# A change to a kernel

A Trainium2 kernel in raw Bass. Each change is traced through the code before it is run; then its result is given, and at the end why.

## The inputs

From the reference program:

~~~python
kernel_name = 'mk_adj_resnorm_d4_adj_r2_0cf339'
~~~

The reference program's inputs, by name, type and shape:

~~~text
x: float32 [32, 256, 128]
adj: float32 [256, 256]
L0_gnn_W1: float32 [256, 128]
L0_gnn_b1: float32 [256]
L0_gnn_g1: float32 [256]
L0_gnn_be1: float32 [256]
L0_gnn_W2: float32 [128, 256]
L0_gnn_b2: float32 [128]
L0_gnn_g2: float32 [128]
L0_gnn_be2: float32 [128]
L1_gnn_W_lin: float32 [128, 128]
L1_gnn_W_val: float32 [128, 128]
L1_gnn_a: float32 [4, 32]
L1_gnn_W_out: float32 [128, 128]
L1_gnn_src: int32 [256]
L1_gnn_dst: int32 [256]
L2_gnn_W1: float32 [128, 256]
L2_gnn_W2: float32 [256, 512]
L2_gnn_W3: float32 [512, 128]
L3_gnn_W: float32 [128, 128]
L3_gnn_a: float32 [256, 1]
~~~

## The kernel

This version passes the check below. Parts that the changes do not touch are left out, as marked.

~~~python
from contextlib import ExitStack
import concourse.bass as bass
from concourse import mybir
F32 = mybir.dt.float32
F32R = mybir.dt.float32r
I32 = mybir.dt.int32
ALU = mybir.AluOpType
ACT = mybir.ActivationFunctionType
AX_X = mybir.AxisListType.X
P = 128
B, N, D = 32, 256, 128
T = N // P
E = 256
ET = E // P
# ... lines 15 to 18 left out
GA, GB = H2A // P, H2B // P
Q = B // 2
IT = Q // 2
W = 2 * N
# ... lines 23 to 27 left out
def build(nc, x, adj, adj_t, w1_t, w2_t, bn_cols, wv_t, wq_t, a_head, wo_t, src,
          dst, edge_cols, l2w1, l2w2, l2w3, l3w, l3a, l3w_t, out):
    ctx = ExitStack()
    with ctx:
        def sb(name, shape, dt=F32, scope=ctx):
            return scope.enter_context(nc.sbuf_tensor(name, shape, dt))
        def sem(name):
            return ctx.enter_context(nc.semaphore(name))
        def hilo(name, shape, scope=ctx):
            return sb(name + "_hi", shape, F32R, scope), sb(name + "_lo", shape, F32R, scope)
        psum = ctx.enter_context(nc.psum_tensor("psum", [P, 8, 512], F32))
        def bank(k, n=1):
            return psum[:, k:k + n, :]
        def gathered_bank(s):
            return bank(2 + 2 * s, 2)
        def in_turn(*makers):
            made = []
            for k, make in enumerate(makers):
                scope = ctx if k == len(makers) - 1 else ExitStack()
                made.append(make(scope))
                if scope is not ctx:
                    scope.close()
            return made
# ... lines 51 to 86 left out
        xn = keep_x[:].rearrange("p q (t j d) -> p q t j d", t=T, j=2)
        oraw = keep_x
        s_adj, s_small, s_edge, s_wts = sem("in_adj"), sem("in_small"), sem("in_edge"), sem("in_weights")
        pz = sem("constants")
        dc, pc = sem("setup_chain_vector"), sem("setup_chain_pool")
# ... lines 92 to 102 left out
        ob = sb("ob", [P, 2, T, 2, D], scope=scope_o)
# ... lines 104 to 113 left out
        def wait_apart(eng, own, signal, value):
            if not isinstance(value, int):
                value = eng.snap(value)
            eng.wait_ge(own, 1)
            eng.wait_ge(signal, value)
# ... lines 119 to 121 left out
        class LayerNorm:
            def __init__(self, tag):
                names = ("added", "stats", "mean", "var", "rstd", "done")
                self.added, self.stats, self.mean, self.var, self.rstd, self.done = (sem(f"ln{tag}_{k}") for k in names)
                self.st = sb(f"ln{tag}_st", [P, 2, 4, 6])
# ... lines 127 to 133 stand in the diff
                for k in range(4):
                    i = dve.bn_stats(ln.st[:, s, k, :], y(s, k // 2, k % 2))
            i.then_inc(ln.stats, 2)
            wait_apart(dve, dc, ln.stats, 2 * p + 2)
            for s in range(2):
                for k in range(4):
                    i = dve.bn_aggr(ln.ag[:, s, k, :], ln.st[:, s, k, :])
# ... lines 141 to 152 stand in the diff
                           ACT.Sqrt, bias=eps[:]).then_inc(ln.var, 1)
        def ln_rstd(dve, p, ln):
            dve.wait_ge(ln.var, p + 1)
            dve.reciprocal(ln.r[:], ln.v[:]).then_inc(ln.rstd, 1)
        def ln_apply(dve, y, dst_of, p, s, ln):
            dve.wait_ge(ln.rstd, p + 1)
# ... lines 159 to 164 stand in the diff
            pe.matmul(o, lhs[0], rhs[1], start=False, stop=False)
            return pe.matmul(o, lhs[1], rhs[0], start=False, stop=stop)
        bnt_ready, t1_done = sem("bnt_ready"), sem("t1_done")
        x1_hi, x1_lo = sem("x1_hi"), sem("x1_lo")
        g_done, g_out, e_done = sem("g_done"), sem("g_out"), sem("e_done")
        z_done, z_ready, l_ready = sem("z_done"), sem("z_ready"), sem("l_ready")
        ve_done, ve_out = sem("ve_done"), sem("ve_out")
        x_in2 = [sem("x_again0"), sem("x_again1")]
        sm = sem("softmax_chain")
        sm_exp, sm_t1, sm_t2 = sem("softmax_exp"), sem("scores_turned"), sem("attn_turned")
        wv_ready, wv_hi_ok, wv_lo_ok, y1_done, y1_out, o1_done = sem("wv_ready"), sem("wv_hi_ok"), sem("wv_lo_ok"), sem("y1_done"), sem("y1_out"), sem("o1_done")
# ... lines 176 to 179 left out
        h2_done, h2_out = sem("h2_done"), sem("h2_out")
# ... lines 181 to 183 left out
        s2_done, s1_out, tm_done, m_step = sem("s2_done"), sem("s1_out"), sem("tm_done"), sem("m_step")
        zt_ready, lk_ready, ex_ready = sem("zt_ready"), sem("lk_ready"), sem("ex_ready")
        exr_done, ext_hi_ok, ext_lo_ok = sem("ex_turned"), sem("ext_hi_ok"), sem("ext_lo_ok")
# ... lines 187 to 192 stand in the diff
                               lambda c: hilo("pt", [P, 2, W], c), lambda c: hilo("s3", [P, 2, T, 2, D], c))
        x3_lo, l1 = in_turn(lambda c: sb("x3_lo", [P, 2, T, 2, D], F32R, c), lambda c: sb("l1", [P, 2, W], scope=c))
        setup1 = ExitStack()
        edge_i = sb("edge_i", [P, 2, E], I32, scope=setup1)
# ... lines 197 to 206 left out
        y1t = sb("y1t", [P, 2, W], scope=late1)
        ext_hi = sb("ext_hi", [P, 2, 2, 2, N], F32R, late1)
        axt = sb("axt", [P, 2, W], scope=late1)
# ... lines 210 to 216 stand in the diff
        ssrc = sb("ssrc", [P, T, E], scope=setup2)
        sdst = sb("sdst", [P, T, E], scope=setup2)
        prod = sb("prod", [P, T, E], scope=setup2)
        diff = sb("diff", [P, 2, E], scope=setup2)
        sq = sb("sq", [P, T, N], scope=setup2)
        adj_dst = sb("adj_dst", [P, T, E], scope=setup2)
# ... lines 223 to 229 stand in the diff
        rank = sb("rank", [P, ET])
        sorted_col = sb("sorted_col", [P, ET])
        dinv = sb("dinv", [P, T])
        root = sb("root", [P, T])
        soft = sb("soft", [P, 2, 4, N])
        m3 = sb("m3", [P, 2, 4])
        s1c = sb("s1c", [P, 2, 4])
        zm = sb("zm", [P, 3, 2, 4])
        rs = sb("rs", [P, 2, 4])
        ri = sb("ri", [P, 2, 4])
        scope0 = ExitStack()
        hraw = sb("hraw", [P, H0 // P, Q, W], scope=scope0)
        scope0.close()
        vall = sb("vall", [P, ET, B, D])
# ... lines 244 to 249 left out
        HALF = P // 2
        SM_STEPS, SM_EXP, SM_RESULT = 10, 5, 9
        block = ctx.enter_context(nc.Block())
        @block.sync
        def _(sp):
            sp.dma_start(adj_sb, adj.rearrange("(t p) m -> p t m", p=P)).then_inc(s_adj, 16)
            sp.dma_start(adjt_sb, adj_t.rearrange("(t p) m -> p t m", p=P)).then_inc(s_adj, 16)
            def load_x(s, q, to):
                sp.dma_start(xin[:, s, 0, :, :], x_nat[:, 0, bass.ds(2 * q, 2), :]).then_inc(to[s], 16)
                sp.dma_start(xin[:, s, 1, :, :], x_nat[:, 1, bass.ds(2 * q, 2), :]).then_inc(to[s], 16)
# ... lines 260 to 272 left out
            sp.wait_ge(x0_lo, Q)
            load_x(0, 0, x_in2)
            load_x(1, 1, x_in2)
            with sp.Fori(1, IT) as p:
                for s in range(2):
                    sp.wait_ge(ln0.added, 2 * p + s - 1)
                    load_x(s, 2 * p + s, x_in2)
            with sp.Fori(0, IT) as p:
                for s in range(2):
                    sp.wait_ge(ln3.done, 2 * p + s + 1)
                    for t in range(T):
                        sp.dma_start(out_nat[:, t, bass.ds(4 * p + 2 * s, 2), :], ob[:, s, t, :, :]).then_inc(stored[s], 16)
# ... lines 285 to 287 left out
        def _(pool):
# ... lines 289 to 343 left out
            pool.tensor_tensor(wgt[1][:], sq[:], wgt[0][:], ALU.subtract).then_inc(wgt_ready, 1)
# ... lines 345 to 353 left out
            pool.tensor_tensor(diff[:, 0, 1:E], sorted_bc[:, 0, 1:E], sorted_bc[:, 0, 0:E - 1], ALU.subtract)
            link(pool.tensor_tensor(diff[:, 1, 0:E - 1], sorted_bc[:, 0, 1:E], sorted_bc[:, 0, 0:E - 1], ALU.subtract))
            link(pool.tensor_scalar(same[:], diff[:], 0.0, None, ALU.is_equal))
            pool.tensor_scalar(reset[:], same[:], 1.0, BIG, ALU.subtract, ALU.mult)
# ... lines 358 to 379 stand in the diff
                v = vall[:, :, bass.ds(2 * q, 2), :].rearrange("p t j (h c) -> p t (j h) c", c=DH)
                w = wv[:, s].rearrange("p t j (h c) -> p t (j h) c", c=DH)
                for t in range(ET):
                    a = attn_t[:, t, bass.ds(2 * HEADS * q, 2 * HEADS)].unsqueeze(2).broadcast_to([P, 2 * HEADS, DH])
                    i = pool.tensor_tensor(w[:, t], v[:, t], a, ALU.mult)
                i.then_inc(wv_ready, 1)
            def split_x(p, s, first):
                q = 2 * p + s
                pool.wait_ge(ln1.done, q + 1)
                if not first:
                    pool.wait_ge(pt_done, q - 1)
                pool.tensor_copy(xs[0][:, s], xn[:, q]).then_inc(xs_hi, 1)
                wait_apart(pool, pz, xs_hi, q + 1)
                pool.tensor_tensor(xs[1][:, s], xn[:, q], xs[0][:, s], ALU.subtract).then_inc(xs_lo, 1)
            def take_x3(p, first):
                for s in range(2):
                    q = 2 * p + s
                    pool.wait_ge(ln2.done, q + 1)
                    if not first:
                        pool.wait_ge(t3_done, q - 1)
                    pool.tensor_copy(x3[:, s], xn[:, q]).then_inc(x3_ready, 1)
            def split_x3(p, first):
                for s in range(2):
                    q = 2 * p + s
                    if not first:
                        wait_apart(pool, pz, ax_done, q - 1)
                    pool.tensor_copy(x3_hi[:, s], xn[:, q]).then_inc(x3_hi_ok, 1)
                    wait_apart(pool, pz, x3_hi_ok, q + 1)
                    pool.tensor_tensor(x3_lo[:, s], xn[:, q], x3_hi[:, s], ALU.subtract).then_inc(x3_lo_ok, 1)
            def step(p, two_ahead=True, ahead=True, behind=True, two_behind=True):
                if two_ahead:
                    for s in range(2):
                        weigh(s, 2 * (p + 2) + s, False)
                if behind:
                    ln_power(pool, p - 1, ln2)
                if ahead:
                    ln_power(pool, p + 1, ln1)
                if behind:
                    take_x3(p - 1, not two_behind)
                if ahead:
                    split_x(p + 1, 0, False)
                if two_behind:
                    ln_power(pool, p - 2, ln3)
                if ahead:
                    split_x(p + 1, 1, False)
                if behind:
                    split_x3(p - 1, not two_behind)
            pool.wait_ge(ve_out, Q // 2)
# ... lines 428 to 449 left out
        def _(dve):
# ... lines 451 to 491 left out
            def agg_low(p):
                for s in range(2):
                    dve.wait_ge(agg_hi, 2 * p + s + 1)
                    dve.tensor_tensor(aggt[1][:, s, :], bank(s)[:, 0, :], aggt[0][:, s, :], ALU.subtract).then_inc(agg_lo, 1)
            def h_stats(p):
                for s in range(2):
                    q = 2 * p + s
                    wait_apart(dve, dc, h_out, q + 1)
# ... lines 500 to 505 left out
            dve.tensor_reduce(rank[:], less[:], AX_X, ALU.add).then_inc(ranks_ready, 1)
# ... lines 507 to 514 left out
            dve.wait_ge(h_stat, Q)
# ... lines 516 to 520 left out
            def coefficients(ks, stats, bias, gamma, beta, turn):
                mean, rstd, scale, shift = (bco[:, c, ks] for c in range(4))
# ... lines 523 to 535 left out
            with dve.Fori(0, IT) as p:
                for s in range(2):
                    q = 2 * p + s
                    dve.wait_ge(o_done, q + 1)
                    dve.tensor_copy(oraw[:, q, :], bank(s)[:, 0, :]).then_inc(o_out, 1)
                    wait_apart(dve, dc, o_out, q + 1)
                    dve.bn_stats(bst2[:, q, :], oraw[:, q, :]).then_inc(o_stat, 1)
# ... lines 543 to 550 stand in the diff
                ln_stats(dve, row(p), p, ln)
                ln_var_eps(dve, p, ln)
            def apply(p, ln):
                for s in range(2):
                    ln_apply(dve, row(p), lambda t, j: row(p)(s, t, j), p, s, ln)
            def sum0(p):
                for s in range(2):
                    q = 2 * p + s
                    dve.wait_ge(t1_done, q + 1)
                    dve.wait_ge(x_in2[s], 32 * (p + 1))
                    dve.tensor_tensor(xn[:, q], bank(s)[:, 0, :].rearrange("p (t j d) -> p t j d", t=T, j=2),
                                      xin[:, s], ALU.add).then_inc(ln0.added, 1)
            def leaky(p):
                for s in range(2):
# ... lines 565 to 572 stand in the diff
                ins.then_inc(sm, 1)
                dve.wait_ge(sm, ss[0])
            score, fwd, top, expo = (sc[0:HALF, k, :] for k in range(4))
            rev = slice(None, None, -1)
            def take_scores(half):
                dve.wait_ge(e_done, (half + 1) * Q // 2)
                sm_link(dve.tensor_copy(esb[:, half], bank(7)[:, 0, 0:2 * P].rearrange(
                    "p (t c) -> p t c", t=ET)[:, :, half * HALF:(half + 1) * HALF]))
            def maxima(half):
                dve.wait_ge(sm_t1, half + 1)
                dve.wait_ge(log_ready, 1)
                sm_link(dve.tensor_tensor(score, bank(6)[0:HALF, 0, 0:E], log_a[0:HALF], ALU.add))
                sm_link(dve.tensor_tensor_scan(fwd, reset[0:HALF, 0, :], score, -BIG, ALU.add, ALU.max))
                sm_link(dve.tensor_tensor_scan(top[:, rev], reset[0:HALF, 1, rev], fwd[:, rev], -BIG, ALU.add, ALU.max))
                sm_link(dve.tensor_tensor(score, score, top, ALU.subtract))
            def normalize(half):
                dve.wait_ge(sm_exp, half + 1)
                sm_link(dve.tensor_tensor_scan(fwd, same[0:HALF, 0, :], expo, 0.0, ALU.mult, ALU.add))
                sm_link(dve.tensor_tensor_scan(top[:, rev], reset[0:HALF, 1, rev], fwd[:, rev], -BIG, ALU.add, ALU.max))
                sm_link(dve.reciprocal(fwd, top))
                sm_link(dve.tensor_tensor(score, expo, fwd, ALU.mult))
            def take_attention(half):
# ... lines 595 to 621 stand in the diff
                dve.tensor_tensor(wv_lo[:, s], wv[:, s], wv_hi[:, s], ALU.subtract).then_inc(wv_lo_ok, 1)
            def both_low(p):
                for s in range(2):
                    weighted_low(p, s)
            both_low(0)
            leaky(IT - 1)
            def add(p, s, done, psum_bank, ln):
                q = 2 * p + s
                dve.wait_ge(done, q + 1)
                dve.tensor_tensor(xn[:, q], bank(psum_bank)[:, 0, :].rearrange("p (t j d) -> p t j d", t=T, j=2), xn[:, q],
                                  ALU.add).then_inc(ln.added, 1)
            def pt_low(p, s):
                dve.wait_ge(pt_hi, 2 * p + s + 1)
                dve.tensor_tensor(pt[1][:, s, :], bank(4 + s)[:, 0, :], pt[0][:, s, :], ALU.subtract).then_inc(pt_lo, 1)
            def h1_low(p, s):
                dve.wait_ge(h1_hi, 2 * p + s + 1)
                dve.scalar_tensor_tensor(out=h1[1][:, s].rearrange("p j t f -> p (j t f)"),
                                         in0=bank(2 * s, 2).rearrange("p k c -> p (k c)"), scalar=0.0,
                                         in1=h1[0][:, s].rearrange("p j t f -> p (j t f)"),
                                         op0=ALU.max, op1=ALU.subtract).then_inc(h1_lo, 1)
            def qt_low(p, s):
                dve.wait_ge(qt_hi, 2 * p + s + 1)
                dve.tensor_tensor(qt[1][:, s], bank(2 * s, 2), qt[0][:, s], ALU.subtract).then_inc(qt_lo, 1)
            def s3_low(p, s):
                dve.wait_ge(s3_hi, 2 * p + s + 1)
                dve.tensor_tensor(s3[1][:, s], bank(s)[:, 0, :].rearrange("p (t j d) -> p t j d", t=T, j=2),
                                  s3[0][:, s], ALU.subtract).then_inc(s3_lo, 1)
            def scores3(p):
# ... lines 650 to 660 left out
                dve.tensor_tensor(zm[:, 0], m3[:], s1c[:], ALU.add).then_inc(m_step, 1)
                dve.wait_ge(m_step, 3 * p + 1)
                dve.scalar_tensor_tensor(out=zm[:, 1], in0=zm[:, 0], scalar=SLOPE, in1=zm[:, 0],
                                         op0=ALU.mult, op1=ALU.max).then_inc(m_step, 1)
                dve.wait_ge(m_step, 3 * p + 2)
                dve.tensor_scalar(zm[:, 2], zm[:, 1], -1.0, None, ALU.mult).then_inc(m_step, 1)
            def leaky3(p):
                for s in range(2):
                    dve.wait_ge(zt_ready, 2 * p + s + 1)
                    z = soft[:, s].rearrange("p k n -> p (k n)")
                    dve.scalar_tensor_tensor(out=z, in0=z, scalar=SLOPE, in1=z, op0=ALU.mult, op1=ALU.max).then_inc(lk_ready, 1)
            def turned_low(p, slots=(0, 1)):
                for s in slots:
                    dve.wait_ge(ext_hi_ok, 2 * p + s + 1)
                    dve.tensor_tensor(ext_lo[:, s].rearrange("p j t n -> p (j t n)"),
                                      bank(2 * s, 2).rearrange("p k c -> p (k c)"),
                                      ext_hi[:, s].rearrange("p j t n -> p (j t n)"), ALU.subtract).then_inc(ext_lo_ok, 1)
            def weights3(p, first):
                if not first:
                    dve.wait_ge(ln3.added, 2 * p)
                dve.wait_ge(ex_ready, 2 * p + 2)
                dve.reciprocal(ri[:], rs[:]).then_inc(r_step, 1)
            def sum3(p, first):
                dve.wait_ge(r_step, p + 1)
                for s in range(2):
# ... lines 686 to 689 left out
                    for t in range(T):
                        for j in range(2):
                            k = 2 * t + j
                            i = dve.scalar_tensor_tensor(
# ... lines 694 to 712 stand in the diff
                if behind:
                    variance(p - 1, ln2, not two_behind)
                if two_behind:
# ... lines 716 to 723 left out
                if two_behind:
                    sum3(p - 2, layer2_first(p))
                    ln_stats(dve, last_sum, p - 2, ln3)
                    ln_var_eps(dve, p - 2, ln3)
# ... lines 728 to 733 stand in the diff
                    leaky3(p - 1)
                for s in range(2):
                    add(p, s, o2_done, 2 + s, ln2)
            def norm3(p):
                for s in range(2):
# ... lines 739 to 754 stand in the diff
            step(IT - 2, two_ahead=False)
            step(IT - 1, two_ahead=False, ahead=False)
            variance(IT - 1, ln2, False)
# ... lines 758 to 774 left out
        def _(act):
            def x0_high(p):
                for s in range(2):
                    act.wait_ge(x_in[s], 32 * (p + 1))
                    act.activation(x0[0][:, s], xin[:, s], ACT.Copy).then_inc(x0_hi, 1)
            def agg_high(p):
                for s in range(2):
                    act.wait_ge(agg_done, 2 * p + s + 1)
                    act.activation(aggt[0][:, s, :], bank(s)[:, 0, :], ACT.Copy).then_inc(agg_hi, 1)
            def h_raw(p):
                for s in range(2):
                    q = 2 * p + s
                    act.wait_ge(h_done, q + 1)
                    act.activation(hraw[:, :, q, :], bank(2 + 2 * s, 2), ACT.Copy).then_inc(h_out, 1)
            act.wait_ge(deg_done, 1)
            act.activation(root_bc[:], bank(0)[:, 0, 0:N], ACT.Sqrt)
            act.activation(root[:], bank(1)[:, 0, 0:T], ACT.Sqrt).then_inc(deg_root, 1)
# ... lines 792 to 801 left out
            act.activation(sorted_col[:], bank(7)[:, 0, 0:ET], ACT.Copy).then_inc(sorted_out, 1)
            def bn_sqrt(ks, turn):
                act.wait_ge(bn_var, turn)
                act.activation(bco[:, 1, ks], bagg[:, ks, 1], ACT.Sqrt, bias=eps[:]).then_inc(bn_root, 1)
# ... lines 806 to 812 left out
            act.activation(adj_dst[:], bank(6)[:, 0, :].rearrange("p (t e) -> p t e", t=T), ACT.Copy).then_inc(adj_dst_out, 1)
            bn_sqrt(slice(2, 3), 2)
            act.wait_ge(bn2_ready, 1)
            def bn_out(p, first):
                for s in range(2):
                    q = 2 * p + s
                    if not first:
                        act.wait_ge(t1_done, q - 1)
                    act.activation(bnt[:, s, :], oraw[:, q, :], ACT.Identity, bias=bco[:, 3, 2:3], scale=bco[:, 2, 2:3]).then_inc(bnt_ready, 1)
            def gathered(p):
# ... lines 823 to 836 stand in the diff
            act.wait_ge(a_edge_done, 1)
            act.activation(log_a[:], bank(6)[:, 0, 0:E], ACT.Ln, bias=log_eps[:]).then_inc(log_ready, 1)
            def softmax_exp(half):
                act.wait_ge(sm, half * SM_STEPS + SM_EXP)
                act.activation(sc[0:HALF, 3, :], sc[0:HALF, 0, :], ACT.Exp).then_inc(sm_exp, 1)
            def weighted_high(p, s, first):
                act.wait_ge(wv_ready, 2 * p + s + 1)
                if not first:
                    act.wait_ge(y1_done, 2 * p + s - 1)
                act.activation(wv_hi[:, s], wv[:, s], ACT.Copy).then_inc(wv_hi_ok, 1)
# ... lines 847 to 869 stand in the diff
            def h1_high(p, s):
                act.wait_ge(h1_done, 2 * p + s + 1)
                act.activation(h1[0][:, s].rearrange("p j t f -> p (j t f)"), bank(2 * s, 2).rearrange("p k c -> p (k c)"),
                               ACT.Relu).then_inc(h1_hi, 1)
            def qt_high(p, s):
                act.wait_ge(qt_done, 2 * p + s + 1)
                act.activation(qt[0][:, s], bank(2 * s, 2), ACT.Copy).then_inc(qt_hi, 1)
            def h2_relu(p, s, g):
                act.wait_ge(h2_done, GB * (2 * p + s) + g + 1)
                act.activation(h2[:, s, g, :], bank(4 + g)[:, 0, :], ACT.Relu).then_inc(h2_out, 1)
            def s3_high(p, s):
                act.wait_ge(s3_done, 2 * p + s + 1)
                act.activation(s3[0][:, s], bank(s)[:, 0, :].rearrange("p (t j d) -> p t j d", t=T, j=2),
                               ACT.Copy).then_inc(s3_hi, 1)
            def turned3(p):
                for s in range(2):
                    act.wait_ge(t3_done, 2 * p + s + 1)
                    act.activation(xt3[:, s, :], bank(4 + s)[:, 0, :], ACT.Copy).then_inc(xt3_out, 1)
# ... lines 888 to 901 left out
            def turned_exps(p, s):
                act.wait_ge(exr_done, 2 * p + s + 1)
                act.activation(ext_hi[:, s].rearrange("p j t n -> p (j t n)"),
                               bank(2 * s, 2).rearrange("p k c -> p (k c)"), ACT.Copy).then_inc(ext_hi_ok, 1)
            def attended(p, s):
                act.wait_ge(ax_done, 2 * p + s + 1)
                act.activation(axt[:, s, :], bank(2 * s)[:, 0, :], ACT.Copy).then_inc(ax_out, 1)
            def step(p, two_ahead=True, ahead=True, behind=True, two_behind=True):
                for s in range(2):
                    pt_high(p, s)
                for s in range(2):
                    if two_behind:
                        exps(p - 2, s)
                    if ahead:
                        y1_turned(p + 1, s, 6 + s)
                    h1_high(p, s)
                for s in range(2):
                    qt_high(p, s)
                if two_ahead:
                    for s in range(2):
                        weighted_high(p + 2, s, False)
                for s in range(2):
                    if two_behind:
                        turned_exps(p - 2, s)
                    for g in range(2):
                        h2_relu(p, 0, 2 * s + g)
                for s in range(2):
                    h2_relu(p, 1, s)
                    if two_behind:
                        attended(p - 2, s)
                for g in range(2, GB):
                    h2_relu(p, 1, g)
                s3_high(p, 0)
                if behind:
                    turned3(p - 1)
                s3_high(p, 1)
# ... lines 938 to 943 stand in the diff
            step(IT - 2, two_ahead=False)
            step(IT - 1, two_ahead=False, ahead=False)
            for p in (IT - 2, IT - 1):
# ... lines 947 to 956 left out
        def _(pe):
# ... lines 958 to 1018 left out
            def turn_out(p, first):
                for s in range(2):
                    q = 2 * p + s
                    pe.wait_ge(bnt_ready, q + 1)
                    if not first:
                        pe.wait_ge(ln0.added, q - 1)
                    for t in range(T):
                        for j in range(2):
                            k = 2 * t + j
                            i = pe.transpose(bank(s)[:, 0, k * P:(k + 1) * P], bnt[:, s, j * N + t * P:j * N + (t + 1) * P], ident[:])
                    i.then_inc(t1_done, 1)
            def gather(p, first):
                for s in range(2):
                    q = 2 * p + s
                    pe.wait_ge(x1_lo, q + 1)
                    if not first:
                        pe.wait_ge(z_ready, q - 1)
                        pe.wait_ge(ve_out, q - 1)
                    for j in range(2):
                        for n, (t, h) in enumerate((t, h) for t in range(T) for h in range(2)):
                            i = pe.matmul(gathered_bank(s)[:, j, :], x1s[h][:, s, t, j, :],
                                          sel[:, t].rearrange("p k e -> p (k e)"), start=(n == 0), stop=(n == 3))
                    i.then_inc(g_done, 1)
            def project(p):
                for s in range(2):
                    pe.wait_ge(g_out, 2 * p + s + 1)
                    pe.matmul(bank(2 + 2 * s)[:, 0, :], wvq[:, 1, :], g1[:, s, :, 0, :], start=True, stop=True).then_inc(z_done, 1)
                    for e in range(ET):
                        for j in range(2):
                            k = 2 * e + j
                            i = pe.matmul(bank(3 + 2 * s)[:, 0, k * D:(k + 1) * D], g1[:, s, j, 1, e * P:(e + 1) * P],
                                          wvq[:, 0, :], start=True, stop=True)
                    i.then_inc(ve_done, 1)
            def score(p):
                for s in range(2):
                    q = 2 * p + s
                    pe.wait_ge(l_ready, q + 1)
                    for e in range(ET):
                        for j in range(2):
                            i = pe.matmul(bank(7)[:, 0, bass.ds(e * P + HEADS * (2 * q + j), HEADS)],
                                          l1[:, s, j * E + e * P:j * E + (e + 1) * P], head_a[:], start=True, stop=True)
                    i.then_inc(e_done, 1)
            turn_out(0, True)
            turn_out(1, False)
            pe.wait_ge(picked, 1)
            for t in range(T):
                i = pe.matmul(bank(6)[:, 0, 0:E], ones[:], prod[:, t, :], start=(t == 0), stop=(t == T - 1))
# ... lines 1066 to 1071 stand in the diff
                pe.wait_ge(log_ready, 1)
                for t in range(ET):
                    i = pe.transpose(bank(6)[0:HALF, 0, t * P:(t + 1) * P], esb[:, half, t, :], ident[:])
                i.then_inc(sm_t1, 1)
            def turn_attention(half):
                pe.wait_ge(sm, half * SM_STEPS + SM_RESULT)
                for t in range(ET):
# ... lines 1079 to 1098 stand in the diff
                    for n, (e, h) in enumerate((e, h) for e in range(ET) for h in (wv_hi, wv_lo)):
                        i = pe.matmul(bank(psum_bank)[:, 0, j * N:(j + 1) * N], h[:, s, e, j, :], sel_src_t[:, e, :],
                                      start=(n == 0), stop=(n == 3))
                i.then_inc(y1_done, 1)
            def output1(p, s, psum_bank):
                pe.wait_ge(y1_out, 2 * p + s + 1)
                for t in range(T):
                    for j in range(2):
                        k = 2 * t + j
                        c = j * N + t * P
                        i = pe.matmul(bank(psum_bank)[:, 0, k * D:(k + 1) * D], y1t[:, s, c:c + P], wot[:], start=True, stop=True)
                i.then_inc(o1_done, 1)
# ... lines 1111 to 1139 left out
            def narrow(p, s):
                pe.wait_ge(h2_out, GB * (2 * p + s + 1))
# ... lines 1142 to 1194 left out
            def step(p, first=False, ahead=True, behind=True, two_behind=True, beside=None):
                for s in range(2):
                    if two_behind:
                        pe.wait_ge(tm_done, 2 * (p - 2) + s + 1)
# ... lines 1199 to 1208 stand in the diff
                            pe.wait_ge(s3_lo, 2 * p)
                        else:
                            pe.wait_ge(ln2.added, 2 * p)
# ... lines 1212 to 1216 left out
                for s in range(2):
# ... lines 1218 to 1220 left out
                    if s == 0 and ahead:
                        pe.wait_ge(ln1.added, 2 * (p + 2))
                    for g in range(2):
                        hidden2(p, 0, 2 * s + g)
                for s in range(2):
                    pe.wait_ge(h2_out, GB * 2 * p + s + 1)
# ... lines 1227 to 1229 left out
                for g in range(2, GB):
                    if two_behind:
                        output3(p - 2, g - 2)
# ... lines 1233 to 1238 stand in the diff
                        turn3(p - 1, s)
                if two_behind:
# ... lines 1241 to 1266 stand in the diff
            pe.wait_ge(ln2.added, Q)
            pe.wait_ge(tm_done, Q - 2)
            for s in range(2):
# ... lines 1270 to 1278 left out
            pe.wait_ge(ln3.added, Q - 2)
# ... lines 1280 to 1309 left out
~~~

## The check

Each version is built for the chip and then run in the instruction-level simulator with its race detector on. The run must end, and the outputs must be finite and agree with the reference within bounds. A version can fail by a data race, a semaphore race, a deadlock, NaN or inf, wrong values, a read of memory that it has not written, or a refusal by the build. The simulator fills memory that was never written with NaN and refuses most reads of bytes that still belong to an earlier tile.

## Change 1, to the kernel above

~~~diff
--- before.py
+++ after.py
@@ -127,7 +127,11 @@
                 self.ag = sb(f"ln{tag}_ag", [P, 2, 4, 2])
                 self.v = sb(f"ln{tag}_v", [P, 2, 4])
                 self.r = sb(f"ln{tag}_r", [P, 2, 4])
+                self.m = sb(f"ln{tag}_m", [P, 2, 4])
+                self.b = sb(f"ln{tag}_b", [P, 2, 4])
+                self.root = sem(f"ln{tag}_root")
         ln0, ln1, ln2, ln3 = (LayerNorm(k) for k in range(4))
+        ln0_done = [sem("ln0_done0"), sem("ln0_done1")]
         def ln_stats(dve, y, p, ln):
             wait_apart(dve, dc, ln.added, 2 * p + 2)
             for s in range(2):
@@ -141,12 +145,17 @@
             i.then_inc(ln.mean, 1)
         def ln_var_eps(dve, p, ln):
             dve.wait_ge(ln.mean, p + 1)
+            dve.tensor_scalar(ln.m[:].rearrange("p s k -> p (s k)"), ln.ag[:].rearrange("p s k c -> p (s k) c")[:, :, 0],
+                              -1.0, None, ALU.mult)
             dve.tensor_scalar(ln.v[:].rearrange("p s k -> p (s k)"), ln.ag[:].rearrange("p s k c -> p (s k) c")[:, :, 1],
                               LN_EPS, None, ALU.add).then_inc(ln.var, 1)
         def ln_power(pool, p, ln):
             pool.wait_ge(ln.var, p + 1)
             pool.tensor_tensor(ln.r[:].rearrange("p s k -> p (s k)"), ln.v[:].rearrange("p s k -> p (s k)"), mhalf[:],
-                               ALU.pow).then_inc(ln.rstd, 1)
+                               ALU.pow).then_inc(ln.root, 1)
+            pool.wait_ge(ln.root, p + 1)
+            pool.tensor_tensor(ln.b[:].rearrange("p s k -> p (s k)"), ln.m[:].rearrange("p s k -> p (s k)"),
+                               ln.r[:].rearrange("p s k -> p (s k)"), ALU.mult).then_inc(ln.rstd, 1)
         def ln_root(act, p, ln):
             act.wait_ge(ln.mean, p + 1)
             act.activation(ln.v[:].rearrange("p s k -> p (s k)"), ln.ag[:].rearrange("p s k c -> p (s k) c")[:, :, 1],
@@ -159,6 +168,12 @@
             for k in range(4):
                 i = dve.tensor_scalar(dst_of(k // 2, k % 2), y(s, k // 2, k % 2), ln.ag[:, s, k, 0:1],
                                       ln.r[:, s, k:k + 1], ALU.subtract, ALU.mult)
+            i.then_inc(ln.done, 1)
+        def ln_scale(act, y, p, s, ln):
+            act.wait_ge(ln.rstd, p + 1)
+            for k in range(4):
+                i = act.activation(y(s, k // 2, k % 2), y(s, k // 2, k % 2), ACT.Identity, bias=ln.b[:, s, k:k + 1],
+                                   scale=ln.r[:, s, k:k + 1])
             i.then_inc(ln.done, 1)
         def three(pe, o, lhs, rhs, start, stop):
             pe.matmul(o, lhs[0], rhs[0], start=start, stop=False)
@@ -187,6 +202,10 @@
         x3_hi_ok, x3_lo_ok = sem("x3_hi_ok"), sem("x3_lo_ok")
         ax_done, ax_out, o3_done, r_step = sem("ax_done"), sem("ax_out"), sem("o3_done"), sem("r_step")
         stored = [sem("stored0"), sem("stored1")]
+        def row(p):
+            return lambda s, t, j: xn[:, 2 * p + s, t, j, :]
+        def last_sum(s, t, j):
+            return ob[:, s, t, j, :]
         x_nat = x.rearrange("b (t n) d -> n t b d", n=P)
         out_nat = out.rearrange("b (t n) d -> n t b d", n=P)
         aggt, pt, s3 = in_turn(lambda c: hilo("aggt", [P, 2, W], c),
@@ -210,7 +229,7 @@
         late1.close()
         bnt = sb("bnt", [P, 2, W])
         x1s = hilo("x1s", [P, 2, T, 2, D])
-        z1 = sb("z1", [P, 2, W])
+        z1, x3 = in_turn(lambda c: sb("z1", [P, 2, W], scope=c), lambda c: sb("x3", [P, 2, T, 2, D], scope=c))
         setup2 = ExitStack()
         perm = sb("perm", [P, ET, E], scope=setup2)
         sorted_bc = sb("sorted_bc", [P, 2, E], scope=setup2)
@@ -223,7 +242,7 @@
         setup2.close()
         xs = hilo("xs", [P, 2, T, 2, D])
         wv = sb("wv", [P, 2, ET, 2, D])
-        sc, x3 = in_turn(lambda c: sb("sc", [P, 4, E], scope=c), lambda c: sb("x3", [P, 2, T, 2, D], scope=c))
+        sc = sb("sc", [P, 4, E])
         ecol_i = sb("ecol_i", [P, 2, ET], I32)
         ecol_f = sb("ecol_f", [P, 2, ET])
         key_col = sb("key_col", [P, ET])
@@ -358,22 +377,24 @@
             pool.tensor_scalar(wa2_bc[:], ones[:], wa[:, 1:2], None, ALU.mult).then_inc(wa2_ready, 1)
             pool.wait_ge(adj_dst_out, 1)
             pool.tensor_tensor(prod[:], adj_dst[:], ssrc[:], ALU.mult).then_inc(picked, 1)
-            def split_x1(p, first):
-                for s in range(2):
-                    q = 2 * p + s
-                    pool.wait_ge(ln0.done, q + 1)
-                    if not first:
-                        pool.wait_ge(g_done, q - 1)
-                    pool.tensor_copy(x1s[0][:, s], xn[:, q]).then_inc(x1_hi, 1)
-                    wait_apart(pool, pz, x1_hi, q + 1)
-                    pool.tensor_tensor(x1s[1][:, s], xn[:, q], x1s[0][:, s], ALU.subtract).then_inc(x1_lo, 1)
+            def split_x1(p, s, first):
+                q = 2 * p + s
+                pool.wait_ge(ln0_done[s], q + 1)
+                if not first:
+                    pool.wait_ge(g_done, q - 1)
+                pool.tensor_copy(x1s[0][:, s], xn[:, q]).then_inc(x1_hi, 1)
+                wait_apart(pool, pz, x1_hi, q + 1)
+                pool.tensor_tensor(x1s[1][:, s], xn[:, q], x1s[0][:, s], ALU.subtract).then_inc(x1_lo, 1)
             ln_power(pool, 0, ln0)
-            split_x1(0, True)
+            for s in range(2):
+                split_x1(0, s, True)
+            ln_power(pool, 1, ln0)
             with pool.Fori(1, IT - 1) as p:
-                ln_power(pool, p, ln0)
-                split_x1(p, False)
-            ln_power(pool, IT - 1, ln0)
-            split_x1(IT - 1, False)
+                split_x1(p, 0, False)
+                ln_power(pool, p + 1, ln0)
+                split_x1(p, 1, False)
+            for s in range(2):
+                split_x1(IT - 1, s, False)
             def weigh(s, q, first):
                 if not first:
                     pool.wait_ge(wv_lo_ok, q - 1)
@@ -543,8 +564,6 @@
             dve.wait_ge(o_stat, Q)
             coefficients(slice(2, 3), [bst2[:].rearrange("p q c -> p (q c)")],
                          bnp[:, 6:7], bnp[:, 7:8], bnp[:, 8:9], 2).then_inc(bn2_ready, 1)
-            def row(p):
-                return lambda s, t, j: xn[:, 2 * p + s, t, j, :]
             def variance(p, ln, first):
                 if not first:
                     wait_apart(dve, dc, ln.done, 2 * p)
@@ -565,8 +584,19 @@
                     dve.wait_ge(z_ready, 2 * p + s + 1)
                     dve.scalar_tensor_tensor(out=l1[:, s, :], in0=z1[:, s, :], scalar=SLOPE, in1=z1[:, s, :],
                                              op0=ALU.mult, op1=ALU.max).then_inc(l_ready, 1)
+            def variance0(p, first):
+                if not first:
+                    for s in range(2):
+                        wait_apart(dve, dc, ln0_done[s], 2 * p)
+                ln_stats(dve, row(p), p, ln0)
+                ln_var_eps(dve, p, ln0)
+            def apply0(p):
+                dve.wait_ge(ln0.rstd, p + 1)
+                for k in range(4):
+                    y = row(p)(0, k // 2, k % 2)
+                    i = dve.tensor_scalar(y, y, ln0.ag[:, 0, k, 0:1], ln0.r[:, 0, k:k + 1], ALU.subtract, ALU.mult)
+                i.then_inc(ln0_done[0], 2)
             dve.wait_ge(o_done, Q)
-            sum0(0)
             ss = [0]
             def sm_link(ins):
                 ss[0] += 1
@@ -595,27 +625,30 @@
                 dve.wait_ge(sm_t2, half + 1)
                 sm_link(dve.tensor_copy(attn_t[:, :, half * HALF:(half + 1) * HALF],
                                         bank(6)[:, 0, 0:ET * HALF].rearrange("p (t c) -> p t c", t=ET)))
-            def body(p, first=False, behind=True):
-                variance(p, ln0, first)
+            def body(p, behind=True):
+                variance0(p + 2, False)
                 if behind:
-                    leaky(p - 2)
-                sum0(p + 1)
-                apply(p, ln0)
-            body(0, True, behind=False)
-            body(1, behind=False)
-            with dve.Fori(2, IT // 2 + 2) as p:
+                    leaky(p - 1)
+                sum0(p + 3)
+                apply0(p + 2)
+            sum0(0)
+            variance0(0, True)
+            sum0(1)
+            apply0(0)
+            variance0(1, False)
+            sum0(2)
+            apply0(1)
+            body(0, False)
+            with dve.Fori(1, IT - 3) as p:
                 body(p)
             take_scores(0)
-            variance(IT - 2, ln0, False)
             leaky(IT - 4)
-            sum0(IT - 1)
+            variance0(IT - 1, False)
             maxima(0)
-            apply(IT - 2, ln0)
+            apply0(IT - 1)
+            leaky(IT - 3)
             normalize(0)
-            variance(IT - 1, ln0, False)
-            leaky(IT - 3)
             take_attention(0)
-            apply(IT - 1, ln0)
             leaky(IT - 2)
             def weighted_low(p, s):
                 dve.wait_ge(wv_hi_ok, 2 * p + s + 1)
@@ -694,19 +727,17 @@
                                 out=ob[:, s, t, j, :], in0=bank(2 * s + 1)[:, 0, k * D:(k + 1) * D], scalar=ri[:, s, k:k + 1],
                                 in1=xn[:, q, t, j, :], op0=ALU.mult, op1=ALU.add)
                     i.then_inc(ln3.added, 1)
-            def last_sum(s, t, j):
-                return ob[:, s, t, j, :]
-            def step(p, two_ahead=True, ahead=True, behind=True, two_behind=True, beside=None):
+            def step(p, two_ahead=True, ahead=True, behind=True, two_behind=True, between=None, beside=None):
                 for s in range(2):
                     pt_low(p, s)
-                if beside:
-                    beside(1)
                 for s in range(2):
                     h1_low(p, s)
                 for s in range(2):
                     if ahead:
                         add(p + 1, s, o1_done, 4 + s, ln1)
                     qt_low(p, s)
+                if between:
+                    between(1)
                 if two_ahead:
                     for s in range(2):
                         weighted_low(p + 2, s)
@@ -728,6 +759,8 @@
                 s3_low(p, 0)
                 if two_behind:
                     norm3(p - 2)
+                if beside:
+                    beside(1)
                 s3_low(p, 1)
                 if behind:
                     scores3(p - 1)
@@ -739,16 +772,14 @@
                     ln_apply(dve, last_sum, lambda t, j: last_sum(s, t, j), p, s, ln3)
             def layer2_first(p):
                 return isinstance(p, int) and p == 2
-            for s in range(2):
-                add(0, s, o1_done, s, ln1)
+            add(0, 0, o1_done, 1, ln1)
+            add(0, 1, o1_done, 6, ln1)
             variance(0, ln1, True)
             take_scores(1)
+            both_low(1)
             apply(0, ln1)
-            maxima(1)
-            both_low(1)
-            normalize(1)
-            step(0, behind=False, two_behind=False, beside=take_attention)
-            step(1, two_behind=False)
+            step(0, behind=False, two_behind=False, beside=maxima)
+            step(1, two_behind=False, between=normalize, beside=take_attention)
             step(2)
             with dve.Fori(3, IT - 2) as p:
                 step(p)
@@ -823,14 +854,19 @@
                 for s in range(2):
                     act.wait_ge(g_done, 2 * p + s + 1)
                     act.activation(g1[:, s].rearrange("p j k e -> p j (k e)"), gathered_bank(s), ACT.Copy).then_inc(g_out, 1)
-            def projected(p):
-                for s in range(2):
-                    q = 2 * p + s
-                    act.wait_ge(z_done, q + 1)
-                    act.activation(z1[:, s, :], bank(2 + 2 * s)[:, 0, :], ACT.Copy).then_inc(z_ready, 1)
-                    act.wait_ge(ve_done, q + 1)
-                    act.activation(vall[:, :, bass.ds(2 * q, 2), :],
-                                   bank(3 + 2 * s)[:, 0, :].rearrange("p (t j d) -> p t j d", t=ET, j=2), ACT.Copy).then_inc(ve_out, 1)
+            def projected(p, s):
+                q = 2 * p + s
+                act.wait_ge(z_done, q + 1)
+                act.activation(z1[:, s, :], bank(2 + 2 * s)[:, 0, :], ACT.Copy).then_inc(z_ready, 1)
+                act.wait_ge(ve_done, q + 1)
+                act.activation(vall[:, :, bass.ds(2 * q, 2), :],
+                               bank(3 + 2 * s)[:, 0, :].rearrange("p (t j d) -> p t j d", t=ET, j=2), ACT.Copy).then_inc(ve_out, 1)
+            def scale0(p):
+                act.wait_ge(ln0.rstd, p + 1)
+                for k in range(4):
+                    y = row(p)(1, k // 2, k % 2)
+                    i = act.activation(y, y, ACT.Identity, bias=ln0.b[:, 1, k:k + 1], scale=ln0.r[:, 1, k:k + 1])
+                i.then_inc(ln0_done[1], 2)
             act.preload_act_table_set("natural_log_exp_and_others")
             for p in range(3):
                 bn_out(p, p == 0)
@@ -847,23 +883,34 @@
             def y1_turned(p, s, psum_bank):
                 act.wait_ge(y1_done, 2 * p + s + 1)
                 act.activation(y1t[:, s, :], bank(psum_bank)[:, 0, :], ACT.Copy).then_inc(y1_out, 1)
-            with act.Fori(0, IT - 3) as p:
+            scale0(0)
+            bn_out(3, False)
+            scale0(1)
+            with act.Fori(0, IT - 4) as p:
                 gathered(p)
-                bn_out(p + 3, False)
-                projected(p)
-            gathered(IT - 3)
-            projected(IT - 3)
-            softmax_exp(0)
-            for p in range(IT - 2, IT):
+                bn_out(p + 4, False)
+                scale0(p + 2)
+                for s in range(2):
+                    projected(p, s)
+            for p in (IT - 4, IT - 3):
                 gathered(p)
-                projected(p)
+                scale0(p + 2)
+                for s in range(2):
+                    projected(p, s)
+                    if (p, s) == (IT - 3, 0):
+                        softmax_exp(0)
+            gathered(IT - 2)
+            for s in range(2):
+                projected(IT - 2, s)
+            gathered(IT - 1)
             for s in range(2):
                 weighted_high(0, s, True)
-            for s in range(2):
-                y1_turned(0, s, 6)
+            y1_turned(0, 0, 6)
+            y1_turned(0, 1, 0)
+            for s in range(2):
+                projected(IT - 1, s)
             for s in range(2):
                 weighted_high(1, s, False)
-            softmax_exp(1)
             def pt_high(p, s):
                 act.wait_ge(pt_done, 2 * p + s + 1)
                 act.activation(pt[0][:, s, :], bank(4 + s)[:, 0, :], ACT.Copy).then_inc(pt_hi, 1)
@@ -938,6 +985,7 @@
                 if behind:
                     sum_scores(p - 1)
             step(0, behind=False, two_behind=False)
+            softmax_exp(1)
             step(1, two_behind=False)
             with act.Fori(2, IT - 2) as p:
                 step(p)
@@ -1066,6 +1114,7 @@
             i.then_inc(a_edge_done, 1)
             turn_out(2, False)
             gather(0, True)
+            turn_out(3, False)
             project(0)
             def turn_scores(half):
                 pe.wait_ge(sm, half * SM_STEPS + 1)
@@ -1079,20 +1128,20 @@
                     i = pe.transpose(bank(6)[:, 0, t * HALF:(t + 1) * HALF], sc[0:HALF, 0, t * P:(t + 1) * P],
                                      ident[0:HALF, 0:HALF])
                 i.then_inc(sm_t2, 1)
-            def body(p, beside=None, ahead=True):
-                if ahead:
-                    turn_out(p + 2, False)
+            with pe.Fori(1, IT - 3) as p:
                 gather(p, False)
-                if beside:
-                    beside(0)
+                turn_out(p + 3, False)
                 score(p - 1)
                 project(p)
-            with pe.Fori(1, IT - 3) as p:
-                body(p)
-            body(IT - 3, turn_scores)
-            body(IT - 2, ahead=False)
+            gather(IT - 3, False)
+            turn_scores(0)
+            score(IT - 4)
+            project(IT - 3)
+            gather(IT - 2, False)
+            score(IT - 3)
+            project(IT - 2)
             turn_attention(0)
-            body(IT - 1, ahead=False)
+            gather(IT - 1, False)
             def attend1(p, s, psum_bank):
                 pe.wait_ge(wv_lo_ok, 2 * p + s + 1)
                 for j in range(2):
@@ -1199,10 +1248,8 @@
                     elif not first:
                         pe.wait_ge(h2_out, GB * 2 * p)
                     mix_x(p, s)
-                if beside:
-                    beside(1)
-                for s in range(2):
-                    if ahead:
+                for s in range(2):
+                    if ahead and not first:
                         attend1(p + 1, s, 6 + s)
                     if not first:
                         if s == 0:
@@ -1233,6 +1280,9 @@
                     pe.wait_ge(h2_out, GB * 2 * p + g + 1)
                     hidden2(p, 1, g)
                 narrow(p, 0)
+                if beside:
+                    pe.wait_ge(h2_out, GB * (2 * p + 1) + 3)
+                    beside(1)
                 if behind:
                     pe.wait_ge(h2_out, GB * (2 * p + 1) + 2)
                     for s in range(2):
@@ -1241,26 +1291,30 @@
                     pe.wait_ge(ln3.added, 2 * (p - 1))
                 narrow(p, 1)
                 if behind:
+                    if beside:
+                        pe.wait_ge(sm, 2 * SM_STEPS)
                     for s in range(2):
                         scores3(p - 1, s)
                 for s in range(2):
                     mix_out(p, s)
             pe.wait_ge(sm, SM_STEPS)
             attend1(0, 0, 6)
+            score(IT - 2)
+            pe.wait_ge(ln0.added, Q)
+            attend1(0, 1, 0)
+            project(IT - 1)
+            output1(0, 0, 1)
+            output1(0, 1, 6)
             score(IT - 1)
-            pe.wait_ge(ln0.added, Q)
-            output1(0, 0, 0)
-            attend1(0, 1, 6)
-            output1(0, 1, 1)
+            pe.wait_ge(ln1.added, 2)
+            attend1(1, 0, 6)
+            pe.wait_ge(sm, SM_STEPS + 1)
+            attend1(1, 1, 7)
             pe.wait_ge(ve_out, Q)
             pe.wait_ge(wgt_ready, 1)
-            turn_scores(1)
-            def last_attention(half):
-                turn_attention(half)
-                pe.wait_ge(sm, 2 * SM_STEPS)
-            step(0, first=True, behind=False, two_behind=False, beside=last_attention)
+            step(0, first=True, behind=False, two_behind=False, beside=turn_scores)
             pe.wait_ge(wa2_ready, 1)
-            step(1, two_behind=False)
+            step(1, two_behind=False, beside=turn_attention)
             with pe.Fori(2, IT - 1) as p:
                 step(p)
             step(IT - 1, ahead=False)
~~~

### Trace

1. Hunks in order.
 - LayerNorm gains `m`, `b` (32 bytes each per norm) and `root`; `ln0_done[2]` is new.
 - `ln_var_eps` also writes `m`; `ln_power` also writes `b` and moves `rstd` to that write. `ln_scale` is new; `row` and `last_sum` move up.
 - `x3` shares bytes with `z1` instead of `sc`; `sc` stands alone.
 - `split_x1` goes per slot on `ln0_done[s]`.
 - DVE: `variance0`, `apply0` (slot 0), new loop bounds, softmax half 1 moved into steps 0 and 1.
 - ACT: `scale0` (slot 1), `projected(p, s)`, `softmax_exp(1)` between steps 0 and 1.
 - PE: `turn_out` three ahead, `attend1`/`output1` on banks 6, 0, 1, 7, `turn_scores(1)` and `turn_attention(1)` inside steps 0 and 1.

2. Norm counts. `apply0(p)` and `scale0(p)` each add 2, so slot s stands at 2p+2. `split_x1` asks for 2p+1 or 2p+2, and `variance0(p)` asks for 2p. DVE applies 0, 1, then body(0..4) gives 2..6, then 7; `scale0` runs 0, 1, then loop p=0..3 gives 2..5, then 6 and 7. All eight rounds are covered on both engines. Can `b` be overwritten while ACT reads it? Pool writes `b` for p+1 after `ln.var` p+2, and DVE raises that only after `wait_apart(dve, dc, ln0_done[s], 2 * p)` for both slots. Ordered.

3. Is `m` complete when Pool reads it? It is issued before the write of `v`, whose increment Pool awaits; VectorE is strict FIFO, and the next operation waits for the earlier pipe to empty. The new operands are SBUF fp32, legal for Pool and for ACT's per-partition bias and scale.

4. Start of layer 1, PE against the others. `turn_out(3)` needs bnt_ready 7 and ln0.added 5. `bn_out(3)` follows `scale0(0)`, which needs rstd 1 from Pool, from `variance0(0)`, from `sum0(0)`. `sum0(2)` follows `variance0(1)`, which needs `scale0(0)` and `apply0(0)`. No cycle. Middle trip p=3: `gather(3)` needs x1_lo 7, hence `apply0(3)` in DVE body(1), whose `leaky(0)` needs `projected(0)`. Progress holds.

5. Softmax half 0. PE scores 0..3 in its loop, so e_done is 8, which is what `take_scores(0)` asks. `turn_scores(0)` waits sm 1 before `score(4)` can touch bank 7. `softmax_exp(0)` waits sm 5, reached by `maxima(0)` after `variance0(7)`. That variance needs `scale0(6)`, issued earlier on ACT. `turn_attention(0)` needs sm 9; `normalize(0)` precedes nothing PE still owes except `leaky(5)`, whose z comes from `projected(5)`: slot 0 is before the exp and slot 1 just after it. The DVE waits there for z_ready 12, and project(5) on PE is not blocked. Closed.

6. Transition banks. `attend1(0,0,6)` follows sm 10. `attend1(0,1,0)` and `output1(0,0,1)` follow ln0.added 16, so banks 0 and 1 are read out. `output1(0,1,6)` waits y1_out 2, so ACT has read bank 6. `attend1(1,0,6)` waits ln1.added 2, and `attend1(1,1,7)` waits sm 11, so `take_scores(1)` has left bank 7. ACT projects round 7 only after y1 of round 0; `score(7)` needs l_ready 16, from `leaky(7)` after `both_low(0)`. No cycle.

7. Softmax half 1. `turn_scores(1)` in step 0 waits h2_out GB+3: the ReLU of g=2 has drained bank 6. `maxima` comes before `s3_low(0,1)`, giving sm 15; `softmax_exp(1)` takes it after ACT step 0. `normalize` in step 1 gives 19, `turn_attention` takes it, `take_attention` gives 20, and PE waits 20 before `scores3`. In step 1, bank 6 is rewritten only after `maxima`: `mix_out(0, 1)`, at the end of step 0, waits s3_lo 2, from `s3_low(0, 1)`. Where Pool awaits sm 20 is in left-out lines, so nothing is concluded there.

8. Now the moved buffer. `sc` is live until step 1, so x3 had to leave it. z1's last reader is `leaky(IT - 1)`, before any ln2.done, so z1 against x3 is ordered. But who else has z1's bytes? `late1.close()` stands directly before `bnt`, `x1s`, `z1`: these lie over the late1 buffers. Bytes: bnt 2·512·4 = 4096; x1s 2·4096 = 8192; z1 4096; together 16384. Late1 prints y1t 4096, ext_hi 2·2·2·256·4 = 8192, axt 4096; together 16384.

9. Could left-out lines put other buffers in late1 below y1t? `setup2.close()` puts xs right at offset 16384. xs (rounds to p+1) is live in the same steps as y1t, ext_hi and axt, so in the passing kernel late1 cannot reach beyond 16384. The three printed buffers fill it exactly. Thus axt occupies 12288..16383, z1's bytes, and now x3's bytes. Each `x3[:, s]` is 2048 bytes, matching `axt[:, s, :]`.

10. Are x3 and axt ever live together? Take step p=2. Pool `take_x3(1)` writes x3 after `ln2.done` 3 and 4 and t3_done 1 and 2. ACT `attended(0, s)` writes axt after `ax_done` s+1 only. PE runs `output3(0, ...)`, which reads axt, and then `turn3(1, s)`, which reads x3. Does ln2.done wait for layer 3 output of round 0? In DVE step, the diff shows every line from `ln_var_eps(dve, p - 2, ln3)` to the scores, with no `apply(p - 1, ln2)` among them, so apply lies in the left-out stretch before `sum3(p - 2, ...)`, the DVE stage that consumes output3. Hence Pool may store x3 for round 1 before or during ACT's store of axt. Pool's waits name neither ax_out nor o3_done; ACT's wait names neither x3_ready nor t3_done for that round.

11. Both orders are bad: if x3 lands first, `attended` overwrites it before `turn3(1)`; if later, it can overwrite axt under `output3`. Engines are unsynchronised without a semaphore, so the two stores are unordered. Previously x3 lay over sc, away from late1. The same pair recurs for every p from 2 to 7. SBUF growth is just 256 bytes, since z1, sc and x3 are 4096 each.

12. Weighing: the counts and banks traced close, and no cycle appears in printed lines. The overlap of x3 with axt is met in step 2 and lacks an ordering wait; the race detector should report it before values are compared. The uncertainty is the left-out allocation lines 197 to 206 and DVE lines 716 to 723. The forecast is a data race in SBUF.

Verdict before the run: it fails with a data race (chance of passing: 24 in 100).

### Result

The version read memory that it had not written, or went out of bounds.

~~~text
RuntimeError: Attempt to read data for sbuf tensor axt (id: 103) accessed memory that's potentially conflicting with
  - x3 (line 33, 
~~~

## Trying a fix

Steps 8 to 11 found it: the message, cut after "line 33,", names `axt` (id 103) as read and `x3` as the conflicting tensor. `x3` must leave `z1`'s bytes. Returning to `sc` costs no space, but needs `sm_t2` at 2, after `sc`'s last read.

~~~diff
--- before.py
+++ after.py
@@ -230,5 +230,5 @@
         bnt = sb("bnt", [P, 2, W])
         x1s = hilo("x1s", [P, 2, T, 2, D])
-        z1, x3 = in_turn(lambda c: sb("z1", [P, 2, W], scope=c), lambda c: sb("x3", [P, 2, T, 2, D], scope=c))
+        z1 = sb("z1", [P, 2, W])
         setup2 = ExitStack()
         perm = sb("perm", [P, ET, E], scope=setup2)
@@ -243,5 +243,5 @@
         xs = hilo("xs", [P, 2, T, 2, D])
         wv = sb("wv", [P, 2, ET, 2, D])
-        sc = sb("sc", [P, 4, E])
+        sc, x3 = in_turn(lambda c: sb("sc", [P, 4, E], scope=c), lambda c: sb("x3", [P, 2, T, 2, D], scope=c))
         ecol_i = sb("ecol_i", [P, 2, ET], I32)
         ecol_f = sb("ecol_f", [P, 2, ET])
@@ -414,4 +414,6 @@
                 pool.tensor_tensor(xs[1][:, s], xn[:, q], xs[0][:, s], ALU.subtract).then_inc(xs_lo, 1)
             def take_x3(p, first):
+                if first:
+                    pool.wait_ge(sm_t2, 2)
                 for s in range(2):
                     q = 2 * p + s
~~~

`take_x3(0)` now stores only after `turn_attention(1)` has read `sc`, and `axt` no longer meets `x3`. PE issues that transpose before `turn3(0)`, and its inputs need nothing that Pool issues after `take_x3(0)`, so no cycle appears. The space total stays as before the patch. The remaining risk is a later fault in left-out lines that the stopped run hid, which weighs less than the closed overlap. Chance of passing: 80 in 100.

The patched version passed the check.

The run confirms that `x3` off `axt`'s bytes, with the added wait, passes; it was not run on a chip. The patch cures the fault. It takes back one part of the change, the sharing with `z1`, and holds `take_x3(0)`, and Pool's work behind it in that step, until `turn_attention(1)` has read `sc`. No run tested the move without the wait, so whether left-out Pool lines already gave that order is not proven.

## Why change 1 failed

The deciding rule is the check's: the simulator refuses most reads of bytes that conflict with another tensor. Before the change `x3` lay over `sc`, away from the closed `late1` buffers, which protected these lines. A chip would likely be harmed: both tensors are live together, and the Trainium skill's overview says that unsynchronised access to the same memory by independent engines is a real hazard.

The trace in hindsight. Steps 8 to 11 reached the real pair; step 12 misjudged how it shows: "the race detector should report it before values are compared". It left out that the check also refuses most reads of bytes in conflict, which stopped the run here.

Step 8 says of `sc` that "x3 had to leave it". The patched version puts `x3` back over `sc` and passes, with `pool.wait_ge(sm_t2, 2)` before the first store. The later softmax called for an order between the two, not for another place.

Step 5 reversed an order: it has `normalize(0)` come before `leaky(5)`, while the changed DVE code calls `leaky(IT - 3)` first and `normalize(0)` after it. Its finding that nothing locks there still holds, since `z_ready` 12 comes from `projected(5, 1)`, which waits for nothing later on DVE.

Step 3 goes too far where it says that the next operation waits for the earlier pipe to empty: the Trainium skill's VectorE page says that an operation that is not held starts earlier, and that DRAIN is not a data-visibility fence. What is left is the step's other ground, that Pool waits on the completion of the later write of `v`, on a strict FIFO engine. The patched version keeps those lines and passes in the simulator, which settles nothing about a chip.

The recounts of `ln0_done` in step 2, of `sm` in step 7 and of the bytes in step 8 hold.

To carry over. When a change moves a tensor into a reused slot, add up the bytes of every closed scope beneath it, not only its named partner, and compare the lifetimes. Two tensors live together on one address can be met as a refused read before any race report.
